# A change to a kernel

A Trainium2 kernel in raw Bass. Each change is traced through the code before it is run; then its result is given, and at the end why.

## The inputs

From the reference program:

~~~python
kernel_name = 'mk_adaln_ffn_d2_seqx_r8_3b3c16'
~~~

The reference program's inputs, by name, type and shape:

~~~text
x: float32 [32, 32, 256]
itok_B_0_7: int32 [32]
L0_cond_weights: float32 [8, 32, 32]
L0_ffn_Wr: float32 [8, 256]
L0_ffn_Wg: float32 [8, 176, 256]
L0_ffn_Wu: float32 [8, 176, 256]
L0_ffn_Wd: float32 [8, 256, 176]
L1_cond_Wg: float32 [256, 1024]
L1_cond_Wu: float32 [256, 1024]
L1_cond_Wd: float32 [1024, 256]
L1_cond_Ag: float32 [8, 256, 16]
L1_cond_Bg: float32 [8, 16, 1024]
L1_cond_Au: float32 [8, 256, 16]
L1_cond_Bu: float32 [8, 16, 1024]
L1_cond_Ad: float32 [8, 1024, 16]
L1_cond_Bd: float32 [8, 16, 256]
L1_ffn_router_w: float32 [16, 256]
L1_ffn_w_gate: float32 [16, 256, 176]
L1_ffn_w_up: float32 [16, 256, 176]
L1_ffn_w_down: float32 [16, 176, 256]
L1_ffn_sh_gate: float32 [256, 704]
L1_ffn_sh_up: float32 [256, 704]
L1_ffn_sh_down: float32 [704, 256]
L1_ffn_sh_gate_w: float32 [256, 1]
~~~

## The kernel

This version passes the check below. Parts that the changes do not touch are left out, as marked.

~~~python
from contextlib import ExitStack
import numpy as np
import concourse.bass as bass
from concourse import mybir
F32 = mybir.dt.float32
F32R = mybir.dt.float32r
BF16 = mybir.dt.bfloat16
I32 = mybir.dt.int32
U32 = mybir.dt.uint32
ALU = mybir.AluOpType
ACT = mybir.ActivationFunctionType
AX_X = mybir.AxisListType.X
P = 128
H = 256
KH = H // P
B, S = 32, 32
N = B * S
# ... lines 18 to 22 left out
I_EXP = 176
E0, K0 = 8, 2
CAP = max(1, int(1.25 * (N * 2 / E0)))
ED = 2
ES = E0 - ED
PAIR_SLOTS = 2 * CAP
PAIR_TILES = PAIR_SLOTS // P
SHARED_AT = CAP // P
OWN = CAP - SHARED_AT * P
# ... lines 32 to 35 left out
E1, K1 = 16, 4
I_SH = 704
LOGIT1 = E1 + 2
I_COND = 1024
L0, COND, SH = 0, 1, 2
STAGES = (L0, COND, SH)
NC = {L0: ED + 1, COND: I_COND // P, SH: -(-I_SH // P)}
C0 = {st: sum(NC[o] for o in STAGES if o < st) for st in STAGES}
SLOT_TILES = N * K1 // P + E1 - 1
RING = 4
XG, XG_OWN = 12, 8
LEAD = 2
TURN_BACK = 2
DOWN_BACK = 4
# ... lines 50 to 55 stand in the diff
assert SLOT_TILES * P - Y0_ROWS <= N * K0
HALF_I = I_EXP // 2
GU_N = 2 * I_EXP
SLOT_COLS = SLOT_TILES + SLOT_TILES % 2
ROUTE_N = 2 * SLOT_COLS
NA = 4
OH_HALF = K1 // 2
LATE = (2, 3, 0, 1)
KIN = {st: KH + (st == COND) for st in STAGES}
MOUT = {st: KH + (st == COND) for st in STAGES}
WIDTH = {st: (2 * KIN[st] + MOUT[st]) * P for st in STAGES}
WMAX = max(WIDTH.values())
I_REST = I_EXP - P
REST_AT = P // 2
Q_PART = P, P, REST_AT + I_REST
Q_KW = sum(Q_PART)
# ... lines 72 to 74 left out
SH_TAIL = I_SH - (NC[SH] - 1) * P
# ... lines 76 to 85 left out
CS_ID, CS_TRI, CS_N = 0, P, 2 * P
# ... lines 87 to 96 left out
W1_PIECES = NC[COND]
# ... lines 98 to 102 left out
def build(nc, d):
    with ExitStack() as ctx:
# ... lines 105 to 118 left out
        w1_raw = sb_under("w1_raw", [P, E1 * GU_N], F32)
        w1_lo = sb("w1_lo", [P, E1 * GU_N], F32R)
        w1_raw1 = sb_under("w1_raw1", [P, E1 * GU_N], F32)
        w1_raw1_b = sb_under("w1_raw1_b", [P, 2 * E1 * GU_N], BF16)
        w1_lo1 = sb("w1_lo1", [P, E1 * GU_N], F32R)
        w1_hi1_f = sb_under("w1_hi1_f", [P, E1 * GU_N], F32)
        w1_hi1_b = sb_under("w1_hi1_b", [P, 2 * E1 * GU_N], BF16)
        w1_hi1 = sb("w1_hi1", [P, E1 * GU_N], F32R)
        oh_val_store = sb_under("oh_val_store", [P, K1 * NT * (SLOT_COLS + ROUTE_N)], BF16)
        lora_store = sb_under("lora_store", [P, E1 * 2 * H], F32R)
        w1_dn = sb("w1_dn", [P, E1 * 2 * H])
        def carve(store, sizes):
            at, parts_of = 0, []
            for n in sizes:
                parts_of.append(store[:, at:at + n])
                at += n
# ... lines 135 to 142 left out
        x_tok, la = carve(w1_dn[:, X_TOK_AT:], [NT * H, 2 * N])
# ... lines 144 to 147 left out
        w1_hi_f = sb_under("w1_hi_f", [P, E1 * GU_N], F32)
        w1_hi = sb("w1_hi", [P, E1 * GU_N], F32R)
        q_raw = carve(w1_hi_f, [DENSE_W] * 2)
        rest_parts = w1_hi[:, DENSE_W:DENSE_W + HALF], w1_hi[:, 6 * DENSE_W:6 * DENSE_W + HALF]
        q_hi, q_lo = (carve(w1_hi[:, (2 + 2 * i) * DENSE_W:(4 + 2 * i) * DENSE_W], [DENSE_W] * 2) for i in range(2))
# ... lines 153 to 157 left out
        in_hi1 = E1 * GU_N - K1 * NT * E1 - KH * N
# ... lines 159 to 167 left out
        q_xe = [[lora_store[:, at:at + KH * CAP].rearrange("p (k n) -> p k n", k=KH) for at in ats]
                for ats in ((0, KH * CAP), (2 * KH * CAP, X_TOK_AT))]
        q_hA0, q_hA1, q_hC0, q_hC1, q_out_rows = carve(w1_dn[:, X_TOK_AT + KH * CAP:], [CAP + OWN] * 4 + [8 * H])
# ... lines 171 to 189 left out
        plane_max = sb("plane_max", [P, K1])
# ... lines 191 to 205 left out
        ahead = sb("ahead", [P, E1])
# ... lines 207 to 219 left out
        own = sb("own", [1, SLOT_TILES], I32)
# ... lines 221 to 261 left out
        t_hidT = [sb(f"t_hidT{i}", [HALF_I, 2, P])[:] for i in range(2)]
        t_hidT += [silu[i][0:HALF_I, I_EXP:I_EXP + 2 * P].rearrange("p (k n) -> p k n", k=2) for i in range(2)]
        t_out = [w_raw[i][:, q * H:(q + 1) * H] for i, q in ((0, 1), (1, 0), (1, 1), (0, 0))]
        def base(t, n=1):
            s, b, at = t // (NT // 2), t % (NT // 2) // 2, t % 2 * H
# ... lines 267 to 275 left out
        Y = [[bank(f"y{m}{s}") for s in range(2)] for m in range(KH)]
        GU = [[bank(f"gu{s}{j}") for j in range(2)] for s in range(2)]
        HA = GU[1]
        logit_ps, rank_ps, slot0_ps = GU[1][0], GU[1][1], Y[1][1][:, 0:2 * Q_COLS]
        row_ps = [Y[0][0], Y[1][0], Y[0][1], Y[1][1]]
        q_gu_ps = [GU[0][0][:, 0:CAP], GU[0][1][:, 0:CAP], GU[1][0][:, 0:CAP]]
        q_two, q_one = Y[0][0], Y[0][1][:, 0:KH * P]
        q_two, q_one = (v.rearrange("p (k n) -> p k n", k=KH) for v in (q_two[:], q_one))
        q_out2_ps, q_out1_ps = Y[1][0], Y[1][1][:, 0:H]
        ROUTE, turn_ps = GU[1]
        at = np.cumsum([0, NT * LOGIT1, NT * E1, E1, ROUTE_N])
        logit1_ps, rank1_ps, count_ps, slot_ps = (ROUTE[:, a:b] for a, b in zip(at[:-1].tolist(), at[1:].tolist()))
        def two_banks(even, odd):
            def of(i):
                par = i % 2
                return (odd if par and i > SPLIT_AT else even)[:, par * H:(par + 1) * H]
            return of
        def free_after(i):
            return i if i <= SPLIT_AT else i - 1
        xgT_ps = two_banks(GU[1][1], Y[1][0])
        hidT_ps = two_banks(GU[1][0], Y[1][1])
        gu_ps = [GU[0][i][:, 0:GU_N] for i in range(2)]
        gu_first = GU[1][0][:, 0:GU_N]
        out_ps = [Y[0][i][:, 0:H] for i in range(2)]
        last_ps = Y[0][PLANES_AT % 2][0:K1, H:H + P]
        assert DOWN_BACK % 2 == 0
# ... lines 302 to 320 left out
        t_in = [sem(f"tile_landed{i}") for i in range(XG_OWN)]
        t_xT = sem("tile_turned")
        t_xh, t_xl = sem("tile_turned_hi"), sem("tile_turned_lo")
        t_gu, t_act, t_hd = sem("tile_gate_up"), sem("tile_silu"), sem("tile_hid")
        t_hT, t_hTs = sem("tile_hid_turned"), sem("tile_hid_sbuf")
        t_dn, t_put = sem("tile_down"), sem("tile_out_ready")
        s_y = [sem(f"tile_rows_written{j}") for j in range(RING)]
        s_tiles, s_sorted, s_open = sem("tiles_in_dram"), sem("slots_sorted"), sem("choice_open")
        s_planes = sem("last_slots_by_partition")
        t_y = [sem(f"choice_rows_landed{t}") for t in range(NT)]
        t_in += t_y[NT - (XG - XG_OWN):]
# ... lines 332 to 336 left out
        s_g, s_u, s_d = sem("gate_done"), sem("up_done"), sem("down_done")
        s_silu, s_prod, s_h = sem("silu_done"), sem("prod_done"), sem("hid_done")
# ... lines 339 to 352 left out
        q_in, q_st, q_rw, q_dw = t_in[0:ES], t_y[0:ES // 2], s_w1[0:2], s_w1[2:5]
        IN_BEFORE = [16 * (PAIR_TILES - SHARED_AT - 1 if q % 2 else SHARED_AT + 1) for q in range(ES)] + [0] * (XG - ES)
        Y_BEFORE = [16 * PAIR_TILES] * (ES // 2) + [0] * (NT - ES // 2)
        for j in range(XG_OWN, XG):
            Y_BEFORE[NT - XG + j] = 16 * len(range(j, SLOT_TILES, XG))
# ... lines 358 to 371 left out
        def expert_cols(q):
            at = q % 2 * OWN
            return slice(at, at + CAP)
# ... lines 375 to 378 left out
        def pair(st, n, s):
            return GU[s if st == L0 or isinstance(n, int) and n == 2 * C0[COND] + 1 else 0]
        def run_tiles(step):
            for i in range(SLOT_TILES):
# ... lines 383 to 387 left out
        def split_cols(q):
            return slice(q * SPLIT_EXP * GU_N, (q + 1) * SPLIT_EXP * GU_N)
        def last_cols(q):
            n = (W1_SPLITS - GU1_FIRST) * SPLIT_EXP * GU_N // GU1_LAST
            return slice(E1 * GU_N - (GU1_LAST - q) * n, E1 * GU_N - (GU1_LAST - q - 1) * n)
        def dn_cols(st):
            return slice(2 * KIN[st] * P, WIDTH[st])
        def select_subject(eng, t):
            dim = [P, t.stop - t.start, S, SUBJ]
            return eng.tensor_tensor(wsel8[:, t], wsub[:].rearrange("p s d -> p d s").unsqueeze(1).broadcast_to(dim),
                                     subj_oh[:, t].unsqueeze(2).broadcast_to(dim), ALU.mult)
        tail_cols = slice(0, KH * P)
        late_ps = [[GU[0][1], GU[1][1]], [GU[0][0], GU[1][0]], [GU[0][0]] * 2, [GU[1][0]] * 2]
        def rows(tail):
            return slice(SH_TAIL if tail else 0, P)
        def tile(i):
            return bass.ds(i, 1)
        def isa(i, lo):
            return not isinstance(i, int) or i >= lo
        def below(i, hi):
            return not isinstance(i, int) or i < hi
        def run_chunks(st, first, last, chunk):
            for c in range(first, last):
                chunk(C0[st] + c, (C0[st] + c) % 2)
        def wait_pos(eng, s, v):
# ... lines 413 to 415 left out
        def _(sp):
# ... lines 417 to 421 left out
            def raw(st, c, par):
                wait_pos(sp, s_w, c - 1)
                sp.dma_start(w_raw[par][:, 0:WIDTH[st]], d["w"][st][bass.ds(c - C0[st], 1)]
# ... lines 425 to 436 left out
            def q_down(q):
                if q == 2:
                    sp.wait_ge(q_get, 1)
                elif q > 2:
# ... lines 441 to 467 left out
            sp.wait_ge(s_h, 2 * NC[L0])
            sp.wait_ge(s_y0, 2)
            def w1_piece(k):
                n = W1_EXP * GU_N
                sp.dma_start(w1_raw[:, k * n:(k + 1) * n], d["w1_gu"][:, k * n:(k + 1) * n]).then_inc(s_w1[k], 16)
                at = E1 * GU_N + k * n
                sp.dma_start(w1_raw1[:, k * n:(k + 1) * n], d["w1_gu"][:, at:at + n]).then_inc(s_w1[k], 16)
# ... lines 475 to 479 left out
            fill = SLOT_TILES * P - Y0_ROWS
            sp.dma_start(d["y_k"][Y0_ROWS:SLOT_TILES * P], d["y_k"][0:fill]).then_inc(s_cleared, 16)
            for c in range(C0[COND] + 2, C0[COND] + NC[COND]):
                cond_chunk(c, c % 2)
            raw_first(SH)
            for c in range(C0[SH] + 2, C0[SH] + 4):
                raw(SH, c, c % 2)
            sp.wait_ge(s_x2c, 4)
            sp.dma_start(d["x2"].rearrange("(t p) h -> p t h", p=P), x_tok[:]).then_inc(s_x2, 16)
            raw(SH, C0[SH] + 4, C0[SH] % 2)
            sp.wait_ge(s_bd, 2)
            sp.wait_ge(s_x2, 16)
            def w1_dn_piece(k):
                w = slice(*(e * 2 * H for e in WD_EXPERTS[k]))
                sp.dma_start(w1_dn[0:HALF_I, w], d["w1_dn"][:, w]).then_inc(s_w1d, 16)
# ... lines 495 to 497 left out
            c, par = C0[SH] + 5, (C0[SH] + 5) % 2
            sp.wait_ge(s_w, c - 1)
            for w in (tail_cols, dn_cols(SH)):
                sp.dma_start(w_raw[par][:, w], d["w"][SH][c - C0[SH], :, w]).then_inc(s_raw[par], 16)
# ... lines 502 to 505 left out
            for i in range(SLOT_TILES):
                sp.wait_ge(t_put, i + 1)
# ... lines 508 to 510 left out
            landed(SLOT_TILES - 1)
# ... lines 512 to 516 left out
        def _(pool):
# ... lines 518 to 532 left out
            def gather0(i):
                j = i % Q_XG
                q = i // PAIR_TILES * 2 + (i % PAIR_TILES > SHARED_AT)
                nc.gpsimd.indirect_dma_start(q_xg[j], None, d["x2"], bass.IndirectOffsetOnAxis(ap=get[:, i:i + 1], axis=0)
                                             ).then_inc(q_in[q], 16)
            def scatter0(i, rows):
                nc.gpsimd.indirect_dma_start(d["y_k"], bass.IndirectOffsetOnAxis(ap=put[:, i:i + 1], axis=0), rows, None
# ... lines 540 to 559 left out
            for p in range(ES // 2):
                for q, at in ((2 * p, 0), (2 * p + 1, SHARED_AT + 1)):
                    if at:
# ... lines 563 to 565 left out
                    for n in range(2):
                        scatter0(p * PAIR_TILES + at + n, out_pair(q)[:, n * H:(n + 1) * H])
# ... lines 568 to 575 left out
            def w1_low(q):
                pool.wait_ge(s_w1h, q + 1)
                w = split_cols(q)
                nc.gpsimd.tensor_tensor(w1_lo[:, w], w1_raw[:, w], w1_hi[:, w].bitcast(F32),
                                        ALU.subtract).then_inc(s_w1l, 1)
            def gu1_low(q):
                pool.wait_ge(s_gu1h, q + 1)
                w = split_cols(q)
                nc.gpsimd.tensor_tensor(w1_lo1[:, w], w1_raw1[:, w], w1_hi1[:, w].bitcast(F32),
                                        ALU.subtract).then_inc(s_gu1l, 1)
            for k in range(NC[COND]):
# ... lines 587 to 591 left out
            low(SH, C0[SH], C0[SH] % 2)
            w1_low(NC[COND] - 1)
            for k in range(1, 3):
                low(SH, C0[SH] + k, (C0[SH] + k) % 2)
            def gather(i, j):
                if i >= XG:
                    pool.wait_ge(t_xT, i - XG + 1)
                nc.gpsimd.indirect_dma_start(xg[j], None, d["x2"], bass.IndirectOffsetOnAxis(ap=get[:, i:i + 1], axis=0)
                                             ).then_inc(t_in[j], 16)
            def choice_rows(k, t):
                n = k * NT + t
                if n == Y_EARLY:
                    pool.wait_ge(t_xT, SLOT_TILES)
                elif n == Y_XG:
                    pool.wait_ge(t_gu, SLOT_TILES)
                if k or t >= NT - (XG - XG_OWN):
                    pool.wait_ge(t_y[t], Y_BEFORE[t] + 16 * k)
                nc.gpsimd.indirect_dma_start(y_row_in[n], None, d["y_k"],
                                             bass.IndirectOffsetOnAxis(ap=slot_s[:, t, k:k + 1], axis=0)).then_inc(t_y[t], 16)
            pool.wait_ge(s_x2, 16)
            pool.wait_ge(t_get, 1)
            for i in range(3):
                gather(i, i)
            for q in range(2):
                pool.wait_ge(s_u, 2 * (C0[SH] + 2) + q + 1)
                for i in range(3 * q + 3, 3 * q + 6):
                    gather(i, i)
            for i in range(9, SLOT_TILES):
                gather(i, i % XG)
            pool.wait_ge(s_sorted, 2)
            for k in range(K1):
                written = pool.value_load(landings[k:k + 1, 0:1], min_val=1, max_val=SLOT_TILES)
# ... lines 624 to 629 left out
        def _(act):
            A = nc.scalar
            def round_gate_up(st, c, par):
                act.wait_ge(s_raw[par], 8 * (c - par) + 16)
                if c == C0[COND]:
                    act.wait_ge(s_d, hid_place(2 * c - 3) + 1)
                else:
                    wait_pos(act, s_d if st == COND else s_u, 2 * c - 2)
                w = gu_cols(st)
                A.activation(w_hi[par][:, w], w_raw[par][:, w], ACT.Copy).then_inc(s_whi, 1)
            def round_down(st, c, par):
                wait_pos(act, s_d, 2 * c - 2)
# ... lines 642 to 646 left out
            def silu_of(st, n, s, tail=False):
                act.wait_ge(*((s_u, n + 1) if tail else (s_g, n + 1)))
                wait_pos(act, s_prod, n - 1)
                gate = pair(st, n, s)[s if tail else 0][0:SH_TAIL if tail else P]
                A.activation(silu[s][rows(tail)], gate, ACT.Silu).then_inc(s_silu, 1)
            def hid_high(st, n, s, tail=False):
                if st == L0:
                    act.wait_ge(s_h, n + 1)
                else:
                    act.wait_ge(s_prod, n + 1)
# ... lines 657 to 659 left out
                else:
                    wait_pos(act, s_d, n - 1)
# ... lines 662 to 671 left out
            def units(st, first):
                run_chunks(st, first, NC[st] - 1, chunk_of(st))
                c = C0[st] + NC[st] - 1
# ... lines 675 to 677 left out
            for s in range(2):
                act.wait_ge(s_xc, s + 1)
                for m in range(KH):
                    A.activation(act_f[:, m, half(s)], Y[m][s][:], ACT.Copy).then_inc(s_actf, 1)
# ... lines 682 to 721 left out
            def spread(c):
                for s in range(2):
                    act.wait_ge(s_sprd, 2 * c + s + 1)
                    A.activation(comb_b[c][:, half(s)], Y[1][s][:], ACT.Copy).then_inc(s_sprS, 1)
            def comb_of_rests(e):
                of = slice(e * REST_AT, (e + 1) * REST_AT)
                act.wait_ge(s_sprS, 2 * e + 2)
                A.activation(comb_b2[of], comb_b[e][of], ACT.Copy).then_inc(s_cb2, 1)
# ... lines 730 to 746 left out
            _, hi, _ = w_of(ED)
# ... lines 748 to 767 left out
            def w1_high(q):
                act.wait_ge(s_w1[q], W1_BEFORE[q] + 32)
                w = split_cols(q)
                A.activation(w1_hi[:, w], w1_raw[:, w], ACT.Copy).then_inc(s_w1h, 1)
            def gu1_high(w):
                A.activation(w1_hi1[:, w], w1_raw1[:, w], ACT.Copy).then_inc(s_gu1h, 1)
# ... lines 774 to 782 left out
            for s in range(2):
                act.wait_ge(s_bd, s + 1)
                for m in range(KH):
                    A.activation(act_f[:, m, half(s)], Y[m][s][:], ACT.Copy).then_inc(s_actf, 1)
# ... lines 787 to 830 left out
            def step(i, j):
                par = j % 2
                act.wait_ge(t_gu, i + 1)
                if i >= 2:
                    act.wait_ge(t_hd, i - 1)
# ... lines 836 to 838 left out
                if 2 <= i < 4:
                    s = i - 2
                    act.wait_ge(s_bt, s + 1)
                    for b in range(2):
                        A.activation(base(s * NT // 2 + 2 * b, 2), Y[b][s][:], ACT.Copy).then_inc(s_bc, 1)
                if i == 2:
                    par = (c + 5) % 2
                    act.wait_ge(s_raw[par], 8 * (c + 5 - par) + 32)
                    act.wait_ge(s_u, 2 * (c + NA))
                    A.activation(w_hi[par][:, tail_cols], w_raw[par][:, tail_cols], ACT.Copy).then_inc(s_whi, 1)
            run_tiles(step)
            act.wait_ge(t_hd, SLOT_TILES)
            for u in LATE:
                s, tail = u % 2, u >= 2
                if tail:
                    act.wait_ge(s_u, 2 * (c + NA) + s + 1)
                else:
                    act.wait_ge(s_g, 2 * (c + NA) + s + 1)
# ... lines 857 to 859 left out
        def _(dve):
# ... lines 861 to 896 left out
            def product(st, n, s, out, tail=False):
# ... lines 898 to 900 left out
                V.tensor_tensor(out[rows(tail)], silu[s][rows(tail)], up[rows(tail)], ALU.mult).then_inc(s_prod, 1)
            def weigh(c, s):
                n = 2 * c + s
                dve.wait_ge(s_prod, n + 1)
# ... lines 905 to 910 left out
            def hid_low(n, s, tail=False):
                dve.wait_ge(s_hh, hid_place(n) + 1)
                if n // 2 != ED:
                    wait_pos(dve, s_d, n - 1)
# ... lines 915 to 1064 left out
            for s in range(2):
                dve.wait_ge(s_y0, s + 1)
                for m in range(KH):
                    V.tensor_tensor(xT[:, m, half(s)], xT[:, m, half(s)], Y[m][s][:], ALU.add).then_inc(s_x1, 1)
# ... lines 1069 to 1198 left out
            V.tensor_tensor(own_cmp, cst1[0:1, CT_TILE:CT_TILE + SLOT_TILES].unsqueeze(2).broadcast_to(dim),
# ... lines 1200 to 1203 left out
            V.tensor_scalar(own[:], own_f[:], float(E1 - 1), None, ALU.min).then_inc(s_ids, 1)
# ... lines 1205 to 1209 left out
            def gu1_last_low(q):
                dve.wait_ge(s_gu1h, GU1_FIRST + q + 1)
                w = last_cols(q)
                V.tensor_tensor(w1_lo1[:, w], w1_raw1[:, w], w1_hi1[:, w].bitcast(F32), ALU.subtract).then_inc(s_gu1l, 1)
# ... lines 1214 to 1225 left out
            def gate_shared(s):
                dve.wait_ge(s_sgb, 2)
                dve.wait_ge(s_d, 2 * (C0[SH] + NA) - 1 + s)
                for m in range(KH):
                    V.tensor_tensor(gated[s][m], Y[m][s][:], sg_b[:, half(s)], ALU.mult).then_inc(s_gated, 1)
# ... lines 1231 to 1234 left out
            def hidden(i):
                dve.wait_ge(t_act, i + 1)
                if i == 1:
                    dve.wait_ge(s_hl, 2 * (c + NA))
                if i >= DEPTH:
                    dve.wait_ge(t_hT, i - DEPTH + 1)
                V.tensor_tensor(t_hid[i % DEPTH], t_silu[i % 2], tile_gu(i)[:, I_EXP:GU_N], ALU.mult).then_inc(t_hd, 1)
            def output(i):
# ... lines 1243 to 1246 left out
                V.tensor_copy(t_out[j], out_ps[i % 2]).then_inc(t_put, 1)
            def turned_hidden(i):
                dve.wait_ge(t_hT, i + 1)
                if i >= DEPTH:
                    dve.wait_ge(t_dn, i - DEPTH + 1)
                V.tensor_copy(t_hidT[i % DEPTH].rearrange("p k n -> p (k n)"), hidT_ps(i)[0:HALF_I]).then_inc(t_hTs, 1)
            def sort_slots(part):
                if part == 0:
                    V.memset(slot_neg[:, :, K1:8], -float(2 * SLOT_TILES * P))
                    chain(V.tensor_scalar(slot_neg[:, :, 0:K1], slot_k[:].rearrange("p k t -> p t k"), -1.0, None, ALU.mult))
                elif part == 1:
# ... lines 1258 to 1260 left out
                elif part == 2:
# ... lines 1262 to 1265 left out
                elif part == 3:
                    dim = [P, NT, K1, K1]
                    chain(V.tensor_tensor(same_slot, same_slot, r_w[:].unsqueeze(2).broadcast_to(dim), ALU.mult))
                elif part == 4:
                    V.reduce_sum(r_ws[:], same_slot, axis=AX_X).then_inc(s_sorted, 1)
                elif part == 5:
                    V.reduce_max(plane_max[:], slot_s[:].rearrange("p t k -> p k t"), axis=AX_X).then_inc(s_planes, 1)
                else:
                    dve.wait_ge(t_dn, PLANES_AT - DOWN_BACK + 1)
                    chain(V.reduce_max(last_slot[:], last_ps, axis=AX_X))
                    chain(V.tensor_scalar(last_tile[:], last_slot[:], P.bit_length() - 1, None, ALU.arith_shift_right))
                    V.tensor_scalar(landings[:], last_tile[:], 1, None, ALU.add).then_inc(s_sorted, 1)
            def step(i, j):
# ... lines 1279 to 1281 left out
                if i < SLOT_TILES - LEAD:
# ... lines 1283 to 1287 left out
                if i >= TURN_BACK:
                    turned_hidden(i - TURN_BACK)
                if i == PLANES_AT:
                    sort_slots(6)
                if i >= DOWN_BACK:
                    output(i - DOWN_BACK)
# ... lines 1294 to 1298 left out
            turned_hidden(SLOT_TILES - 2)
            output(SLOT_TILES - 4)
            turned_hidden(SLOT_TILES - 1)
            for i in range(SLOT_TILES - 3, SLOT_TILES):
                output(i)
            def late_product(u):
                n, tail = 2 * (c + NA) + LATE.index(u), u >= 2
                dve.wait_ge(s_u, n + 1)
                dve.wait_ge(s_silu, n + 1)
                up = late_ps[u][1]
                V.tensor_tensor(late_hid[u][rows(tail)], late_silu[u][rows(tail)], up[rows(tail)], ALU.mult).then_inc(s_prod, 1)
            def add_choice(n):
                k, t = n // NT, n % NT
                dve.wait_ge(t_y[t], Y_BEFORE[t] + 16 * (k + 1))
                if k:
                    dve.wait_ge(s_fadd[t], k)
                V.scalar_tensor_tensor(out=base(t), in0=y_row_in[n], scalar=r_ws[:, t, k:k + 1], in1=base(t),
                                       op0=ALU.mult, op1=ALU.add).then_inc(s_fadd[t], 1)
            def add_choices(n0, n1):
                for n in range(n0, n1):
                    add_choice(n)
            def add_shared(t):
                s, q = t // (NT // 2), t % (NT // 2)
                dve.wait_ge(s_d, 2 * (c + NC[SH]) - 1 + s)
                dve.wait_ge(s_fadd[t], K1)
                V.scalar_tensor_tensor(out=base(t), in0=Y[q // 2][s][:, (q % 2) * H:(q % 2 + 1) * H], scalar=sg[:, t:t + 1],
                                       in1=base(t), op0=ALU.mult, op1=ALU.add).then_inc(s_fadd[t], 1)
            dve.wait_ge(s_bc, 2 * KH)
            add_choices(0, 4)
            late_product(2)
            add_choices(4, 5)
            late_product(3)
            add_choices(5, 8)
            late_product(0)
            add_choices(8, 13)
            late_product(1)
            add_choices(13, K1 * NT - 2)
# ... lines 1336 to 1341 left out
        def _(pe):
            T = nc.tensor
            def mm3(out, w, x, start, stop):
                T.matmul(out, w[0], x[0], start=start, stop=False)
                T.matmul(out, w[0], x[1], start=False, stop=False)
                return T.matmul(out, w[1], x[0], start=False, stop=stop)
# ... lines 1348 to 1351 left out
            for s in range(2):
                pe.wait_ge(s_in[f"xtok{s}"], 16)
                for t in range(s * NT // 2, (s + 1) * NT // 2):
                    pe.wait_ge(s_blk, t // 2 + 1)
                    for m in range(KH):
                        last = T.matmul(Y[m][s][:, (t % 4) * P:(t % 4 + 1) * P], x_tok[:, t, m * P:(m + 1) * P],
                                        wblk[:, t].rearrange("p b d -> p (b d)"), start=True, stop=True)
                last.then_inc(s_xc, 1)
            def logits(ps, done, off, ne, behind_half=None):
                pe.wait_ge(s_in["routers"], 16)
                for t in range(NT):
                    if t % 4 == 0:
                        pe.wait_ge(s_actf, done + (t // 4 + 1) * KH)
                    for k in range(KH):
                        last = T.matmul(ps[:, t * ne:(t + 1) * ne], act_f[:, k, t * P:(t + 1) * P],
# ... lines 1367 to 1371 left out
            eye = cst[:, CS_ID:CS_ID + P]
            def x_by_rows(s):
                pe.wait_ge(s_in["cst"], 16)
                for t in range(s * NT // 2, (s + 1) * NT // 2):
                    for m in range(KH):
                        at = t % 2 * H + m * P
                        last = T.transpose(row_ps[t // 2][:, at:at + P], act_f[:, m, t * P:(t + 1) * P], eye)
                    if t % 2:
                        last.then_inc(s_x0t, 1)
            def slots0():
                pe.wait_ge(s_oh0, 1)
                pe.wait_ge(s_x0c, 4)
                for k in range(K0):
                    for t in range(NT):
                        last = T.matmul(slot0_ps, oh_row0[:, :, k, t], oh_val0[:, :, :, k, t], start=k == 0 and t == 0,
                                        stop=k == K0 - 1 and t == NT - 1)
                last.then_inc(s_slot0, 1)
            def comb_spread(c):
                pe.wait_ge(s_cmb, 1)
                pe.wait_ge(q_get, 1)
                if True:
                    for s in range(2):
                        if c:
                            pe.wait_ge(s_sprS, s + 1)
                        for t in range(NT // 2):
                            last = T.matmul(Y[1][s][:, t * P:(t + 1) * P],
                                            comb[:, s * NT // 2 + t, c:c + 1].broadcast_to([P, P]), eye, start=True, stop=True)
                        last.then_inc(s_sprd, 1)
            def q_turn_in(q):
                p, at = q // 2 * PAIR_TILES, q % 2 * (SHARED_AT + 1)
                tiles_of = [(p + at + n, q_two[:, :, n * P:(n + 1) * P]) for n in range(2)]
                if not at:
                    tiles_of.append((p + SHARED_AT, q_one))
                pe.wait_ge(q_in[q], 16 * len(tiles_of))
                for i, out in tiles_of:
                    for k in range(KH):
                        last = T.transpose(out[:, k], q_xg[i % Q_XG][:, k * P:(k + 1) * P], eye)
                last.then_inc(q_turn, 1)
            def q_gate_up(q):
# ... lines 1411 to 1416 left out
                else:
                    pe.wait_ge(s_prod, 4)
                at = 0
                for ps, n in zip(q_gu_ps, Q_PART):
                    for k in range(KH):
                        w = slice(k * Q_KW + at, k * Q_KW + at + n)
                        last = mm3(ps[0:n], (q_hi[b][:, w], q_lo[b][:, w]), [v[:, k] for v in q_xe[b]], k == 0, k == KH - 1)
                    last.then_inc(q_gu, 1)
                    at += n
            def q_down(q):
                b, of = q % 2, q_dn[q % 3]
# ... lines 1428 to 1435 left out
                def product(ps, at, start, stop):
                    T.matmul(ps, q_hA[b][:, at:at + P], of[:, 0:H], start=start, stop=False)
                    return T.matmul(ps, q_hC[b][:, at:at + P], of[:, H:2 * H], start=False, stop=stop)
# ... lines 1439 to 1463 left out
            def gate_up(st, c, par, s, lora=False, between=None, tail=False):
# ... lines 1465 to 1468 left out
                if not (lora and s == 1):
                    wait_pos(pe, s_silu, n + 1 - back)
                    if st == L0 or between:
                        wait_pos(pe, s_prod, n + 1 - back)
# ... lines 1473 to 1478 left out
                for j, done in ((0, s_g), (1, s_u)):
                    if j and between:
                        between()
                    if j and st != L0 and not between and not (lora and s == 1):
                        wait_pos(pe, s_prod, n + 1 - back)
# ... lines 1484 to 1491 left out
            def down(st, c, par, s, start=False, stop=False, tail=False):
# ... lines 1493 to 1498 left out
                for m in order:
                    if start and m == KH:
                        pe.wait_ge(s_prod, 2 * C0[COND] + 2)
                    off = (2 * KIN[st] + m) * P
                    closed = stop and (st != COND or m == KH)
                    last = mm3((Y[m][s] if m < KH else HA[s])[:], parts(w_of(c)[1:], rows(tail), slice(off, off + P)),
# ... lines 1505 to 1507 left out
                last.then_inc(s_d, 1)
# ... lines 1509 to 1513 left out
            def finish(st):
                c = C0[st] + NC[st] - 1
# ... lines 1516 to 1554 left out
            for s in range(2):
                a_cols = [[slice(SM_A + (k * 2 + j) * P, SM_A + (k * 2 + j + 1) * P) for k in range(KH)] for j in range(2)]
                for j in range(2):
                    for k in range(KH):
                        if j == 0:
                            pe.wait_ge(s_acth, 2 * KH + KH * s + k + 1)
                        T.matmul(Y[j][s][:], small_hi[:, a_cols[j][k]], act_hi[:, k, half(s)], start=k == 0, stop=False)
                        T.matmul(Y[j][s][:], small_lo[:, a_cols[j][k]], act_hi[:, k, half(s)], start=False, stop=False)
                for j in range(2):
                    for k in range(KH):
                        if j == 0:
                            pe.wait_ge(s_actl, 2 * KH + KH * s + k + 1)
                        last = T.matmul(Y[j][s][:], small_hi[:, a_cols[j][k]], act_lo[:, k, half(s)], start=False, stop=k == KH - 1)
# ... lines 1568 to 1573 left out
            run_chunks(COND, 2, NC[COND] - 1, lambda c, par: middle(COND, c, par))
            finish(COND)
            for s in range(2):
                pe.wait_ge(s_lal, 4 + s + 1)
                for m in range(KH):
                    off = SM_BD + m * P
                    last = mm3(Y[m][s][:], parts(SMALL, A, slice(off, off + P)), parts(LA, A, 0, half(s)), False, True)
                last.then_inc(s_bd, 1)
            def ranks1():
# ... lines 1583 to 1585 left out
                T.matmul(rank1_ps, tri[:], oh, start=True, stop=False)
                for b in range(1, NT):
                    T.matmul(rank1_ps[:, b * E1:total], ones[:], oh[:, 0:total - b * E1], start=False,
                             stop=b == NT - 1)
                for b in range(NT):
                    last = T.matmul(count_ps, ones[:], oh[:, b * E1:(b + 1) * E1], start=b == 0, stop=b == NT - 1)
                last.then_inc(s_rank, 1)
            def spread_gate(s):
# ... lines 1594 to 1597 left out
                for t in range(NT // 2):
                    q = s * NT // 2 + t
                    last = T.matmul(turn_ps[:, t * P:(t + 1) * P], sg[:, q:q + 1].broadcast_to([P, P]), eye, start=True, stop=True)
                last.then_inc(s_sgp, 1)
            def slots(h):
                pe.wait_ge(s_ohs, h + 1)
                for k in range(h * OH_HALF, (h + 1) * OH_HALF):
                    for t in range(NT):
                        last = T.matmul(slot_ps, oh_row[:, :, k, t], oh_val[:, k, t].rearrange("p j c -> p (j c)"), start=k == 0 and t == 0,
                                        stop=k == K1 - 1 and t == NT - 1)
                last.then_inc(s_slot, 1)
            def turn_x2(b):
                if b:
                    pe.wait_ge(s_x2c, b)
                for t in range(2 * b, 2 * b + 2):
                    for m in range(KH):
                        last = T.transpose(turn_ps[:, (t % 2) * H + m * P:(t % 2) * H + (m + 1) * P],
                                           act_f[:, m, t * P:(t + 1) * P], eye)
# ... lines 1616 to 1625 stand in the diff
                    last = T.transpose(xgT_ps(i)[:, k * P:(k + 1) * P], xg[j][:, k * P:(k + 1) * P], eye)
                last.then_inc(t_xT, 1)
            c = C0[SH]
            def shared_gu(k, s, between=None):
                gate_up(SH, c + k, (c + k) % 2, s, between=between)
            def shared_dn(k, s):
                down(SH, c + k, (c + k) % 2, s, start=k == 0, stop=k == NA - 1)
            logits(logit1_ps, 2 * KH, SM_R1, LOGIT1)
            pe.wait_ge(s_actl, 5 * KH)
            shared_gu(0, 0)
# ... lines 1636 to 1647 left out
            shared_dn(1, 0)
            slots(1)
            spread_gate(0)
            shared_gu(2, 0)
            shared_dn(1, 1)
            spread_gate(1)
            shared_gu(2, 1)
            shared_dn(2, 0)
            shared_gu(3, 0)
            shared_dn(2, 1)
# ... lines 1658 to 1663 stand in the diff
                if i == 1:
# ... lines 1665 to 1673 stand in the diff
                    T.matmul(ps, xgT_hi[par][:, k_part[k]], w_lo, start=False, stop=False)
                pe.wait_ge(t_xl, i + 1)
# ... lines 1676 to 1706 stand in the diff
                    for m in range(KH):
                        last = T.transpose(Y[t // 2][s][:, (t % 2) * H + m * P:(t % 2) * H + (m + 1) * P],
# ... lines 1709 to 1729 stand in the diff
                step(i, of)
            turn_hidden(SLOT_TILES - 2)
            tile_down(SLOT_TILES - 4, of[SLOT_TILES - 4])
            turn_hidden(SLOT_TILES - 1)
            for i in range(SLOT_TILES - 3, SLOT_TILES):
                tile_down(i, of[i])
            def late_gate_up(s):
                k4 = c + NA
                pe.wait_ge(s_wg, k4 + 1)
                if s:
                    pe.wait_ge(s_prod, 2 * (c + NA) + 2)
                for j, done in ((0, s_g), (1, s_u)):
                    for k in range(KH):
                        off = (j * KH + k) * P
                        ins = mm3(late_ps[s][j][:], parts((w_hi[k4 % 2], w_lo[k4 % 2]), A, slice(off, off + P)),
                                  parts(ACTV, A, k, half(s)), k == 0, k == KH - 1)
                    ins.then_inc(done, 1)
            def late_tail(s):
                k5 = c + NA + 1
                pe.wait_ge(s_wg, k5 + 1)
                for k in range(KH):
                    ins = mm3(late_ps[2 + s][0][:], parts((w_hi[k5 % 2], w_lo[k5 % 2]), A, slice(k * P, (k + 1) * P)),
                              parts(ACTV, A, k, half(s)), k == 0, k == KH - 1)
                ins.then_inc(s_u, 1)
            def late_down(q, s, tail):
                par, u = (c + q) % 2, 2 * (q - NA) + s
                pe.wait_ge(s_prod, 2 * (c + NA) + LATE.index(u) + 1)
                for t in range(NT // 2):
                    ins = T.matmul(Y[t // 2][s][:, (t % 2) * H:(t % 2 + 1) * H],
                                   late_hid[u][rows(tail), t * P:(t + 1) * P], w_raw[par][rows(tail), dn_cols(SH)],
                                   start=tail and t % 2 == 0, stop=not tail and t % 2 == 1)
                ins.then_inc(s_d, 1)
            pe.wait_ge(t_hd, SLOT_TILES)
            for s in range(2):
                late_tail(s)
            for s in range(2):
                late_gate_up(s)
            pe.wait_ge(t_put, SLOT_TILES)
            for s in range(2):
                late_down(NA + 1, s, True)
            for s in range(2):
                late_down(NA, s, False)
def chunks(gate, up, down):
    k, i = gate.shape
    n = i // P
    def cols(w):
        return w.reshape(k // P, P, n, P).transpose(2, 1, 0, 3).reshape(n, P, k)
    return np.ascontiguousarray(np.concatenate([cols(gate), cols(up), down.reshape(n, P, -1)], axis=2))
def on_partitions(w):
    return w.reshape(KH, P, -1).transpose(1, 0, 2)
def kernel(**inputs):
    import concourse.bacc as bacc
    from concourse.bass_utils import run_bass_kernel_spmd as run
# ... lines 1783 to 1790 left out
    w0 = chunks(dense_rows(g0).T, dense_rows(u0).T, dense_rows(d0))
    w0s = np.zeros((ES, P, Q_GU + Q_DN), np.float32)
    for k in range(KH):
        g, u = (w[ED:, :, k * P:(k + 1) * P].transpose(0, 2, 1) for w in (g0, u0))
        at = k * Q_KW
        w0s[:, :, at:at + P], w0s[:, :, at + P:at + 2 * P] = g[:, :, 0:P], u[:, :, 0:P]
        w0s[:, :, at + 2 * P:at + 2 * P + I_REST] = g[:, :, P:]
        w0s[:, :, at + 2 * P + REST_AT:at + 2 * P + REST_AT + I_REST] = u[:, :, P:]
# ... lines 1799 to 1807 left out
    rest = np.zeros((1, P, WIDTH[SH]), np.float32)
# ... lines 1809 to 1812 left out
    w1_gu = w1_gu.reshape(E1, KH, P, GU_N).transpose(2, 1, 0, 3).reshape(P, -1)
    w1_dn = a["L1_ffn_w_down"].reshape(E1, 2, HALF_I, H).transpose(2, 0, 1, 3).reshape(HALF_I, -1)
# ... lines 1815 to 1817 left out
    routers = np.concatenate([
        on_partitions(a["L0_ffn_Wr"].T).reshape(P, -1),
        on_partitions(np.concatenate([a["L1_ffn_router_w"].T, a["L1_ffn_sh_gate_w"], np.zeros((H, 1), np.float32)],
                                     axis=1)).reshape(P, -1)], axis=1)
    cst = np.zeros((P, CS_N), np.float32)
    cst[:, CS_ID:CS_ID + P] = np.eye(P)
# ... lines 1824 to 1837 left out
    arrays = {
        "w0s": w0s, "cst0": cst0, "cst1": cst1, "w1_gu": w1_gu, "w1_dn": w1_dn, "cst": cst, "idx": a["itok_B_0_7"].reshape(1, B),
        "idx_t": np.repeat(a["itok_B_0_7"].reshape(NT, BG), S, axis=1).T, "small": small, "routers": routers,
        "wsub": np.tile(a["L0_cond_weights"].transpose(1, 0, 2), (BG, 1, 1)),
        "x_tok": x.reshape(NT, P, H).transpose(1, 0, 2), "xT": on_partitions(x.T), "w0": w0, "wc": wc,
# ... lines 1843 to 1848 left out
    d["w"] = {L0: d["w0"], COND: d["wc"], SH: d["ws"]}
    d["x2"] = nc.dram_tensor("x2", (N, H), F32, kind="Internal").ap()
    d["y_k"] = nc.dram_tensor("y_k", (SLOT_TILES * P, H), F32, kind="Internal").ap()
# ... lines 1852 to 1855 left out
~~~

## The check

Each version is built for the chip and then run in the instruction-level simulator with its race detector on. The run must end, and the outputs must be finite and agree with the reference within bounds. A version can fail by a data race, a semaphore race, a deadlock, NaN or inf, wrong values, a read of memory that it has not written, or a refusal by the build. The simulator fills memory that was never written with NaN and refuses most reads of bytes that still belong to an earlier tile.

## Change 1, to the kernel above

~~~diff
--- before.py
+++ after.py
@@ -50,6 +50,8 @@
 Y_EARLY, Y_XG = 16, 28
 DEPTH = 4
 SPLIT_AT = 6
+STEADY = 8
+AT_ONCE = 8
 SORT_AT = 8
 PLANES_AT = SORT_AT + 8
 Y0_ROWS = N * K0 + Q_TILES * P
@@ -1616,10 +1618,10 @@
                 last.then_inc(s_x2t, 1)
             def turn_in(i):
                 j = i % XG
-                pe.wait_ge(t_in[j], IN_BEFORE[j] + i // XG * 16 + 16)
+                pe.wait_ge(t_in[j], IN_BEFORE[j] + 16 // XG * (i - j) + 16)
                 if i == SPLIT_AT + 1:
                     pe.wait_ge(s_bc, 2 * KH)
-                if i >= 1:
+                if 1 <= i <= STEADY:
                     pe.wait_ge(t_xh, free_after(i))
                     pe.wait_ge(t_xl, free_after(i))
                 for k in range(KH):
@@ -1658,6 +1660,13 @@
             turn_in(0)
             shared_gu(3, 1)
             turn_in(1)
+            def gate_up_cols(e):
+                return [[w[:, bass.ds(e * GU_N, GU_N)] for w in pair_of] for pair_of in ((w1_hi, w1_lo), (w1_hi1, w1_lo1))]
+            def down_cols(e):
+                return [w1_dn[0:HALF_I, bass.ds((e * 2 + k) * H, H)] for k in range(2)]
+            def addresses(cols):
+                for w in cols:
+                    pe.lower_ap(w)
             def tile_gate_up(i, e):
                 par, ps = i % 2, tile_gu(i)
                 pe.wait_ge(t_xh, i + 1)
@@ -1665,9 +1674,9 @@
                     pe.wait_ge(s_silu, 2 * (c + NA))
                 elif i == 2:
                     pe.wait_ge(s_prod, 2 * (c + NA))
-                elif i > 2:
+                elif 2 < i <= STEADY:
                     pe.wait_ge(t_hd, i - 1)
-                whole = [[w[:, bass.ds(e * GU_N, GU_N)] for w in pair_of] for pair_of in ((w1_hi, w1_lo), (w1_hi1, w1_lo1))]
+                whole = gate_up_cols(e)
                 k_part = [slice(k * P, (k + 1) * P) for k in range(KH)]
                 for k, (w_hi, w_lo) in enumerate(whole):
                     T.matmul(ps, xgT_hi[par][:, k_part[k]], w_hi, start=k == 0, stop=False)
@@ -1676,31 +1685,35 @@
                 for k, (w_hi, _) in enumerate(whole):
                     last = T.matmul(ps, xgT_lo[par][:, k_part[k]], w_hi, start=False, stop=k == KH - 1)
                 last.then_inc(t_gu, 1)
-            def turn_hidden(i):
-                pe.wait_ge(t_hd, i + 1)
+            def turn_hidden(i, waited=False):
+                if not waited:
+                    pe.wait_ge(t_hd, i + 1)
                 if i >= 1:
                     pe.wait_ge(t_hTs, free_after(i))
                 for k in range(2):
                     last = T.transpose(hidT_ps(i)[0:HALF_I, k * P:(k + 1) * P],
                                        t_hid[i % DEPTH][:, k * HALF_I:(k + 1) * HALF_I], eye)
                 last.then_inc(t_hT, 1)
-            def tile_down(i, e):
-                pe.wait_ge(t_hTs, i + 1)
+            def tile_down(i, e, waited=False, ahead_of=None):
+                if not waited:
+                    pe.wait_ge(t_hTs, i + 1)
                 if i == 0:
                     pe.wait_ge(s_w1d, 16 * len(WD_EXPERTS))
                 if i < 2:
                     pe.wait_ge(s_bc, KH * (i + 1))
                 else:
                     pe.wait_ge(t_put, i - 1)
-                if i == PLANES_AT - DOWN_BACK:
-                    pe.wait_ge(s_planes, 1)
-                    T.transpose(last_ps, plane_max[:], eye)
-                for k in range(2):
-                    last = T.matmul(out_ps[i % 2], t_hidT[i % DEPTH][:, k], w1_dn[0:HALF_I, bass.ds((e * 2 + k) * H, H)],
-                                    start=k == 0, stop=k == 1)
+                for k, w in enumerate(down_cols(e)):
+                    if k and ahead_of:
+                        pe.wait_ge(t_hd, ahead_of - 1)
+                    last = T.matmul(out_ps[i % 2], t_hidT[i % DEPTH][:, k], w, start=k == 0, stop=k == 1)
                 last.then_inc(t_dn, 1)
-            def expert(i):
-                return pe.value_load(own[0:1, tile(i)], min_val=0, max_val=E1 - 1)
+            def experts(i):
+                n = min(AT_ONCE, SLOT_TILES - i)
+                _, values = nc.values_load_multi_w_load_instructions(
+                    own[0:1, i:i + n], engines=(mybir.EngineType.PE,), min_val=0, max_val=E1 - 1,
+                    skip_runtime_bounds_check_because="own counts the experts whose last tile lies ahead, at most E1 - 1 by its min")
+                return values
             def turn_base(s):
                 pe.wait_ge(s_res, KH * (s + 1))
                 for t in range(4):
@@ -1709,21 +1722,28 @@
                                            xT[:, m, (4 * s + t) * P:(4 * s + t + 1) * P], eye)
                 last.then_inc(s_bt, 1)
             def step(i, of):
+                steady = i > STEADY
                 tile_gate_up(i, of[i])
                 if i + 1 < SLOT_TILES:
-                    of[i + 1] = expert(i + 1)
+                    if (i + 1) % AT_ONCE == 0:
+                        of += experts(i + 1)
+                    for pair_of in gate_up_cols(of[i + 1]):
+                        addresses(pair_of)
+                if i >= DOWN_BACK:
+                    addresses(down_cols(of[i - DOWN_BACK]))
                 if i < 2:
                     shared_dn(3, i)
                 if i < SLOT_TILES - LEAD:
                     turn_in(i + LEAD)
                 if i >= TURN_BACK:
-                    turn_hidden(i - TURN_BACK)
+                    turn_hidden(i - TURN_BACK, waited=steady)
                 if 2 <= i < 4:
                     turn_base(i - 2)
                 if i >= DOWN_BACK:
-                    tile_down(i - DOWN_BACK, of[i - DOWN_BACK])
+                    tile_down(i - DOWN_BACK, of[i - DOWN_BACK], waited=steady,
+                              ahead_of=i + 1 if STEADY <= i < SLOT_TILES - 1 else None)
             pe.wait_ge(s_ids, 1)
-            of = {0: expert(0)}
+            of = list(experts(0))
             pe.wait_ge(s_w1l, W1_SPLITS)
             pe.wait_ge(s_gu1l, GU1_FIRST + GU1_LAST)
             for i in range(SLOT_TILES):
~~~

### Trace

1. The hunks in order.
 - Constants STEADY = 8 and AT_ONCE = 8 are added.
 - `turn_in`: the landing threshold on `t_in[j]` is rewritten, and the `t_xh`/`t_xl` waits stop after i = 8.
 - New helpers `gate_up_cols`, `down_cols` and `addresses`. They slice `w1_hi`, `w1_lo`, `w1_hi1`, `w1_lo1` and `w1_dn`.
 - `tile_gate_up`: the `t_hd` wait stops after i = 8.
 - `turn_hidden`: the `t_hd` wait becomes optional.
 - `tile_down`: the `t_hTs` wait becomes optional. The block with `s_planes` and the transpose into `last_ps` goes. A `t_hd` wait appears between the two matmuls.
 - `expert` becomes `experts`, loading up to eight entries of `own`.
 - `step` and the preamble follow these changes.

2. Sizes. N = 1024, K1 = 4 and E1 = 16 give SLOT_TILES = 32 + 15 = 47, so i runs 0..46. XG = 12, DEPTH = 4, LEAD = 2, TURN_BACK = 2, DOWN_BACK = 4, PLANES_AT = 16.

3. The landing threshold. `16 // XG` is 1, so the term is i - j = 12·(i // 12), where it was 16·(i // 12). Over IN_BEFORE:
 - i = 0: 16, before 16.
 - i = 12: 28, before 32.
 - i = 24: 40, before 48.
 - i = 36: 52, before 64.

 Can an earlier gather alone meet the new value? The totals after the first, second and third gathers are 16, 32 and 48, so 28, 40 and 52 each still need the matching gather to have begun counting. On the chip this is unsound: the Trainium skill's DMA page says the 16 engines post their increments separately and only the full 16 means that all data landed. With 28, the PE may turn a tile that is 12/16 counted. If the simulator posts +16 in one step, the wait is met at the same moment as before. This is a real weakening whose visibility depends on how the increment is posted.

4. Removed `t_xh`/`t_xl` waits. `turn_in(i)` for i ≥ 9 runs in step i - 2, after `tile_gate_up(i - 2)`, which waits for both at i - 1. `free_after(i)` for i > 6 is i - 1. At i = 9, step 7 has waited for 8 and 8 is needed. At i = 46, step 44 has waited for 45 and 45 is needed. Each dropped wait repeats an earlier one on the same queue.

5. Removed `t_hd` waits. `tile_gate_up(9)` needs t_hd ≥ 8. Step 8 calls `tile_down(4, ..., ahead_of=9)`, which waits for 8 before its second matmul. Step 45 passes ahead_of = 46 and waits for 45, which `tile_gate_up(46)` needs. `turn_hidden(i - 2, waited=True)` from i = 9 needs i - 1, and the previous step waited for exactly that. These hold through the last trip.

6. Removed `t_hTs` wait. `tile_down(i - 4)` needs i - 3. In the same step `turn_hidden(i - 2)` waits `free_after(i - 2)`, which is i - 3 for i ≥ 9. At i = 9 that is free_after(7) = 6, and tile_down(5) needs 6. Closed.

7. Does the inserted `t_hd` wait make a cycle? In step i the PE holds tile_down(i - 4) until hidden(i - 1). That product needs t_gu ≥ i, already issued, and t_hT ≥ i - 4, issued in earlier steps. On DVE, `output(i - 4)` is in step i. The lines placing `hidden` within the DVE step are left out, but the printed dependences show no need of tile_down(i - 4).

8. Expert loads. `of` begins with entries 0..7. Steps 7, 15, 23, 31 and 39 append eight each, and the last batch is min(8, 47 - 40) = 7, ending at 46. Step i needs of[i + 1] and of[i - 4], and both exist. `own` is complete by `s_ids`. At most about a dozen values are alive. How the builder allocates their registers is not printed.

9. The removed planes block. The old lines were `pe.wait_ge(s_planes, 1)` and `T.transpose(last_ps, plane_max[:], eye)` at tile_down(12). Is that transpose reissued elsewhere in the diff? `step`, `turn_hidden`, the helpers and the epilogue contain no other write of `last_ps`. Yet DVE still runs `sort_slots(6)` at i = 16: it waits t_dn ≥ 13, then does `V.reduce_max(last_slot[:], last_ps, axis=AX_X)`. `plane_max` is computed and nothing printed reads it any longer.

10. What `last_ps` now holds. PLANES_AT % 2 = 0, so it is `Y[0][0][0:4, 256:384]`. Gate-up products and tile outputs use other columns or banks: `out_ps[0]` takes columns 0..255. The last writer is `turn_base(0)` at step 2: t = 1, m = 0 writes columns 256..383 with transposed `xT`. These bytes are written and finite, so there is no NaN here. Accumulation starts in that bank clear bits, not data, by the Trainium skill's PSUM page. A bank conflict is also closed: tile_down(14) waits t_put ≥ 13, and output(12) follows the DVE read on DVE's queue.

11. Consequence. The maximum of 128 residual activations is a few units, where a maximum slot number up to 47·128 - 1 belongs. Shifting right by 7 gives 0, and `landings` becomes 1 for planes of ordinary activation size. That is inside value_load's range 1..47, so a bound need not stop it. Pool loads `written` from it after s_sorted ≥ 2. The lines using it are left out, but the name, its range and the `s_y` ring show a count of output tiles to be awaited.

12. The effect on gathers. `choice_rows` for n = 0..15 has no further wait on finished tiles; n = 16 waits only for all tiles to be turned. s_sorted reaches 2 around DVE step 16, when output(12) is not yet copied. Plane 0 and plane 1 rows of tokens in later tiles are therefore gathered before their y_k rows are stored. Part of y_k is not NaN by then: layer 0's scatters and `sp.dma_start(d["y_k"][Y0_ROWS:SLOT_TILES * P], d["y_k"][0:fill])` have filled it. Rows filled so hold layer-0 outputs, which `add_choice` weights and adds to `base`.

13. Weighing. The lost transpose bites on every schedule. Stale rows enter the sum for a large share of tokens, far beyond rounding. The same overlap is also an unordered DRAM read and write, which could be reported first if the detector follows indirect gathers by row. The short landing threshold is secondary. The forecast is wrong finite values, with a DRAM data race as the nearest alternative.

Verdict before the run: it gives wrong values (chance of passing: 4 in 100).

### Result

The version failed with a semaphore race.

~~~text
SemaphoreRace: PE (I-4799) waits for semaphore $164 tile_landed0 >= 76, which can be met part-way through Pool (I-617) (incremented it to 80): on hardware the wait may pass before all of it has landed.
~~~

## Trying a fix

Step 3 found this: for `tile_landed0`, `IN_BEFORE[0]` is 48, so at i = 12 PE waits for 48 + 12 + 16 = 76 where Pool's gather counts to 80. The repair restores 16 per round, and also the transpose into `last_ps` whose loss steps 9 to 12 trace.

~~~diff
--- before.py
+++ after.py
@@ -1619,5 +1619,5 @@
             def turn_in(i):
                 j = i % XG
-                pe.wait_ge(t_in[j], IN_BEFORE[j] + 16 // XG * (i - j) + 16)
+                pe.wait_ge(t_in[j], IN_BEFORE[j] + i // XG * 16 + 16)
                 if i == SPLIT_AT + 1:
                     pe.wait_ge(s_bc, 2 * KH)
@@ -1704,4 +1704,7 @@
                 else:
                     pe.wait_ge(t_put, i - 1)
+                if i == PLANES_AT - DOWN_BACK:
+                    pe.wait_ge(s_planes, 1)
+                    T.transpose(last_ps, plane_max[:], eye)
                 for k, w in enumerate(down_cols(e)):
                     if k and ahead_of:
~~~

Each landing wait again equals a full gather's count: 64, 80, 96 and 112 on `tile_landed0`. The transpose runs after `t_put` reaches 11, so `output(10)` has left the bank, and before the matmuls whose `t_dn` of 13 releases the DVE read. The remaining risks are the `s_planes` wait beside the new `t_hd` wait, whose DVE order is partly left out, and the registers of `experts`. Neither looks likely to fail. Chance of passing: 88 in 100.

The patched version passed the check.

The pass confirms both hunks together; neither was run alone, so the need for the restored transpose rests on the printed reader `sort_slots(6)`, and the patched version was not run on a chip. The patch cures the fault: PE now waits for the whole count. It gives up the rewritten threshold and the dropped `s_planes` block, while the batched expert loads, early addresses and removed waits stay.

## Why change 1 failed

The rule is the one that step 3 takes from the Trainium skill's DMA page: a wait between two full multiples of 16 above its base does not show that the data landed. Before the change, `i // XG * 16` kept every threshold on a whole gather. A chip could be harmed too: at i = 12 `T.transpose` could read `xg[0]` while up to four engines' shares are missing.

The trace in hindsight. Step 3 found the line and the rule, but step 13 called it "secondary". Step 3 made its visibility depend on "If the simulator posts +16 in one step", although the check lists semaphore races and 28 is no total that a whole number of gathers reaches. Its table counts above `IN_BEFORE`, so its 28 against 32 is right. The PE reaches this wait in step 10, through `turn_in(12)`, before the `last_ps` read at step 16 and before any output is compared. That order was printed.

The second fault, the dropped `T.transpose(last_ps, plane_max[:], eye)`, is real in the printed lines, since `sort_slots(6)` still reads `last_ps`. The fault's effect on the outputs was not run, and step 13 carried it to "every schedule" although the lines using `written` are left out. Step 12 also dated the early gathers from s_sorted alone: Pool first issues `gather(i, i % XG)` up to i = 46, which waits for t_xT ≥ 35, met only by `turn_in(34)` in PE step 32, so they could not start near step 16.

To carry over. When a change rewrites the threshold of a wait on a DMA semaphore, evaluate it with the real constants for the later trips as well as the first: if it falls between two full multiples of 16 above the base, and nothing else orders the end of that DMA before the wait, the wait can be met part-way through the DMA, which is a semaphore race.
